# Dumps of the mixer's intermediate tensors (h, rmat, hs) to DRAM from the sync engine's queue

A Trainium2 kernel in raw Bass, reviewed for correctness before it was run.

## The reference

~~~python
import numpy as np
import jax
import jax.numpy as jnp
def _softmax(x, axis=-1):
    return jax.nn.softmax(x, axis=axis)
def _gelu(x):
    return jax.nn.gelu(x, approximate=True)
def _silu(x):
    return jax.nn.silu(x)
def _sigmoid(x):
    return jax.nn.sigmoid(x)
def _layernorm(x, axis=-1, eps=1e-05):
    m = jnp.mean(x, axis=axis, keepdims=True)
    v = jnp.var(x, axis=axis, keepdims=True)
    return (x - m) / jnp.sqrt(v + eps)
def _scatter_add(tgt, idx, src, axis=0):
    return tgt.at[idx].add(src)
def _segment_sum(src, seg, n):
    return jax.ops.segment_sum(src, seg, n)
kernel_name = 'mk_vit_tower_cls_d2_tok_img768_r4_66144b'
def setup_inputs(seed: int=0):
    np.random.seed(seed)
    _w = jnp.asarray
    def _rec_inputs():
        import jax
        import jax.numpy as jnp
        _rk = jax.random.key(seed)
        x = -0.00016672 + 0.999947 * jax.random.normal(jax.random.fold_in(_rk, 1), (32, 3, 64, 64), jnp.float32)
        cls_tok = 0.02 * jax.random.normal(jax.random.fold_in(_rk, 5), (1, 1, 192), jnp.float32)
        return (x, cls_tok)
    x, cls_tok = _rec_inputs()
    def _L0_tok_setup():
        import jax, jax.numpy as jnp
        import numpy as np
        PATCH = 16
        def _unfold_patches(x):
            B, C, H, W = x.shape
            gh, gw = (H // PATCH, W // PATCH)
            x = x.reshape(B, C, gh, PATCH, gw, PATCH)
            x = x.transpose(0, 2, 4, 1, 3, 5)
            return x.reshape(B, gh * gw, C * PATCH * PATCH)
        key = jax.random.key(seed)
        k1, k2, k3 = jax.random.split(key, 3)
        x = jax.random.normal(k1, (64, 3, 96, 96), dtype=jnp.float32)
        in_feat = 3 * PATCH * PATCH
        W = jax.random.normal(k2, (192, in_feat), dtype=jnp.float32) * (1.0 / np.sqrt(in_feat))
        b = jax.random.normal(k3, (192,), dtype=jnp.float32) * 0.01
        return {'x': x, 'W': W, 'b': b}
    _L0_tok_all = _L0_tok_setup()
    _L0_tok_in = {k: v for k, v in _L0_tok_all.items() if k in ('W', 'b')}
    del _L0_tok_all
    def _L0_attn_setup():
        import jax, jax.numpy as jnp
        import numpy as np
        B, N, C, H = (8, 256, 192, 12)
        D = C // H
        SCALE = D ** (-0.5)
        key = jax.random.key(seed)
        ks = jax.random.split(key, 5)
        s = lambda k, sh, fan: jax.random.normal(k, sh, jnp.float32) * fan ** (-0.5)
        return {'x': jax.random.normal(ks[0], (B, N, C), jnp.float32), 'w_qkv': s(ks[1], (C, 3 * C), C), 'b_qkv': jnp.zeros((3 * C,), jnp.float32), 'w_l': s(ks[2], (H, H), H), 'b_l': jnp.zeros((H,), jnp.float32), 'w_w': s(ks[3], (H, H), H), 'b_w': jnp.zeros((H,), jnp.float32), 'w_proj': s(ks[4], (C, C), C), 'b_proj': jnp.zeros((C,), jnp.float32)}
    _L0_attn_all = _L0_attn_setup()
    _L0_attn_in = {k: v for k, v in _L0_attn_all.items() if k in ('w_qkv', 'b_qkv', 'w_l', 'b_l', 'w_w', 'b_w', 'w_proj', 'b_proj')}
    del _L0_attn_all
    def _L0_ffn_setup():
        import jax, jax.numpy as jnp
        import numpy as np
        E = 16
        K = 4
        H = 192
        I = 384
        LIMIT = 7.0
        ALPHA = 1.702
        EPS = 1e-05
        def rmsnorm(x, scale):
            xf = x.astype(jnp.float32)
            inv = jax.lax.rsqrt(jnp.mean(xf * xf, axis=-1, keepdims=True) + EPS)
            return (xf * inv).astype(x.dtype) * scale
        def swiglu(x, limit=LIMIT, alpha=ALPHA):
            x_glu = x[..., ::2]
            x_lin = x[..., 1::2]
            x_glu = jnp.minimum(x_glu, limit)
            x_lin = jnp.clip(x_lin, -limit, limit)
            return x_glu * jax.nn.sigmoid(alpha * x_glu) * (x_lin + 1.0)
        key = jax.random.key(seed)
        ks = jax.random.split(key, 7)
        s = 0.02
        return {'x': jax.random.normal(ks[0], (2, 256, H), dtype=jnp.float32), 'norm_scale': jnp.ones((H,), dtype=jnp.float32), 'gate_w': jax.random.normal(ks[1], (E, H), dtype=jnp.float32) * s, 'gate_b': jnp.zeros((E,), dtype=jnp.float32), 'mlp1_w': jax.random.normal(ks[2], (E, 2 * I, H), dtype=jnp.float32) * s, 'mlp1_b': jax.random.normal(ks[3], (E, 2 * I), dtype=jnp.float32) * s, 'mlp2_w': jax.random.normal(ks[4], (E, H, I), dtype=jnp.float32) * s, 'mlp2_b': jax.random.normal(ks[5], (E, H), dtype=jnp.float32) * s}
    _L0_ffn_all = _L0_ffn_setup()
    _L0_ffn_in = {k: v for k, v in _L0_ffn_all.items() if k in ('norm_scale', 'gate_w', 'gate_b', 'mlp1_w', 'mlp1_b', 'mlp2_w', 'mlp2_b')}
    del _L0_ffn_all
    def _L1_attn_setup():
        import jax, jax.numpy as jnp
        import numpy as np
        B, S, D = (8, 1024, 192)
        NB = D // 3
        def _quat_rotate(h_blocks, biv):
            norm_b = jnp.maximum(jnp.linalg.norm(biv, axis=-1, keepdims=True), 1e-08)
            half = norm_b * 0.5
            w = jnp.cos(half)[..., 0]
            s = (jnp.sin(half) / norm_b)[..., 0]
            qx = s * biv[..., 2]
            qy = -s * biv[..., 1]
            qz = s * biv[..., 0]
            vx, vy, vz = (h_blocks[..., 0], h_blocks[..., 1], h_blocks[..., 2])
            tx = 2.0 * (qy * vz - qz * vy)
            ty = 2.0 * (qz * vx - qx * vz)
            tz = 2.0 * (qx * vy - qy * vx)
            rx = vx + w * tx + (qy * tz - qz * ty)
            ry = vy + w * ty + (qz * tx - qx * tz)
            rz = vz + w * tz + (qx * ty - qy * tx)
            return jnp.stack([rx, ry, rz], axis=-1)
        key = jax.random.key(seed)
        ks = jax.random.split(key, 6)
        x = jax.random.normal(ks[0], (B, S, D), jnp.float32)
        Wb = jax.random.normal(ks[1], (D, NB * 3), jnp.float32) * 0.02
        bb = jnp.zeros((NB * 3,), jnp.float32)
        Wd = jax.random.normal(ks[2], (D, 1), jnp.float32) * 0.02
        bd = jnp.full((1,), 1.4, jnp.float32)
        Wi = jax.random.normal(ks[3], (D, D), jnp.float32) * 0.02
        bi = jax.random.normal(ks[4], (D,), jnp.float32) * 0.02
        gamma = jnp.ones((D,), jnp.float32)
        beta = jnp.zeros((D,), jnp.float32)
        return dict(x=x, Wb=Wb, bb=bb, Wd=Wd, bd=bd, Wi=Wi, bi=bi, gamma=gamma, beta=beta)
    _L1_attn_all = _L1_attn_setup()
    _L1_attn_in = {k: v for k, v in _L1_attn_all.items() if k in ('Wb', 'bb', 'Wd', 'bd', 'Wi', 'bi', 'gamma', 'beta')}
    del _L1_attn_all
    def _L1_ffn_setup():
        import jax, jax.numpy as jnp
        import numpy as np
        D_MODEL = 192
        D_FF = 768
        NUM_EXPERTS = 8
        EXPERT_CAPACITY = 256
        key = jax.random.key(seed)
        k0, k1, k2, k3 = jax.random.split(key, 4)
        hidden_states = jax.random.normal(k0, (2, 256, D_MODEL), dtype=jnp.float32)
        router_w = jax.random.normal(k1, (D_MODEL, NUM_EXPERTS), dtype=jnp.float32) * D_MODEL ** (-0.5)
        wi = jax.random.normal(k2, (NUM_EXPERTS, D_MODEL, D_FF), dtype=jnp.float32) * D_MODEL ** (-0.5)
        wo = jax.random.normal(k3, (NUM_EXPERTS, D_FF, D_MODEL), dtype=jnp.float32) * D_FF ** (-0.5)
        return {'hidden_states': hidden_states, 'router_w': router_w, 'wi': wi, 'wo': wo}
    _L1_ffn_all = _L1_ffn_setup()
    _L1_ffn_in = {k: v for k, v in _L1_ffn_all.items() if k in ('router_w', 'wi', 'wo')}
    del _L1_ffn_all
    return {'x': x, 'cls_tok': cls_tok, 'L0_tok_W': _L0_tok_in['W'], 'L0_tok_b': _L0_tok_in['b'], 'L0_attn_w_qkv': _L0_attn_in['w_qkv'], 'L0_attn_b_qkv': _L0_attn_in['b_qkv'], 'L0_attn_w_l': _L0_attn_in['w_l'], 'L0_attn_b_l': _L0_attn_in['b_l'], 'L0_attn_w_w': _L0_attn_in['w_w'], 'L0_attn_b_w': _L0_attn_in['b_w'], 'L0_attn_w_proj': _L0_attn_in['w_proj'], 'L0_attn_b_proj': _L0_attn_in['b_proj'], 'L0_ffn_norm_scale': _L0_ffn_in['norm_scale'], 'L0_ffn_gate_w': _L0_ffn_in['gate_w'], 'L0_ffn_gate_b': _L0_ffn_in['gate_b'], 'L0_ffn_mlp1_w': _L0_ffn_in['mlp1_w'], 'L0_ffn_mlp1_b': _L0_ffn_in['mlp1_b'], 'L0_ffn_mlp2_w': _L0_ffn_in['mlp2_w'], 'L0_ffn_mlp2_b': _L0_ffn_in['mlp2_b'], 'L1_attn_Wb': _L1_attn_in['Wb'], 'L1_attn_bb': _L1_attn_in['bb'], 'L1_attn_Wd': _L1_attn_in['Wd'], 'L1_attn_bd': _L1_attn_in['bd'], 'L1_attn_Wi': _L1_attn_in['Wi'], 'L1_attn_bi': _L1_attn_in['bi'], 'L1_attn_gamma': _L1_attn_in['gamma'], 'L1_attn_beta': _L1_attn_in['beta'], 'L1_ffn_router_w': _L1_ffn_in['router_w'], 'L1_ffn_wi': _L1_ffn_in['wi'], 'L1_ffn_wo': _L1_ffn_in['wo']}
def reference(x, cls_tok, L0_tok_W, L0_tok_b, L0_attn_w_qkv, L0_attn_b_qkv, L0_attn_w_l, L0_attn_b_l, L0_attn_w_w, L0_attn_b_w, L0_attn_w_proj, L0_attn_b_proj, L0_ffn_norm_scale, L0_ffn_gate_w, L0_ffn_gate_b, L0_ffn_mlp1_w, L0_ffn_mlp1_b, L0_ffn_mlp2_w, L0_ffn_mlp2_b, L1_attn_Wb, L1_attn_bb, L1_attn_Wd, L1_attn_bd, L1_attn_Wi, L1_attn_bi, L1_attn_gamma, L1_attn_beta, L1_ffn_router_w, L1_ffn_wi, L1_ffn_wo):
    import jax
    import jax.numpy as jnp
    def _L0_tok_ref(x, W, b):
        import jax, jax.numpy as jnp
        import numpy as np
        PATCH = 16
        def _unfold_patches(x):
            B, C, H, W = x.shape
            gh, gw = (H // PATCH, W // PATCH)
            x = x.reshape(B, C, gh, PATCH, gw, PATCH)
            x = x.transpose(0, 2, 4, 1, 3, 5)
            return x.reshape(B, gh * gw, C * PATCH * PATCH)
        patches = _unfold_patches(x)
        return jnp.einsum('blk,ek->ble', patches, W) + b
    def _L0_attn_ref(x, w_qkv, b_qkv, w_l, b_l, w_w, b_w, w_proj, b_proj):
        import jax, jax.numpy as jnp
        import numpy as np
        B, N, C, H = (8, 256, 192, 12)
        D = C // H
        SCALE = D ** (-0.5)
        Bq, Nq, Cq = x.shape
        qkv = (x @ w_qkv + b_qkv).reshape(Bq, Nq, 3, H, D).transpose(2, 0, 3, 1, 4)
        q, k, v = (qkv[0] * SCALE, qkv[1], qkv[2])
        attn = jnp.einsum('bhnd,bhmd->bhnm', q, k)
        attn = jnp.einsum('bhnm,hg->bgnm', attn, w_l) + b_l[None, :, None, None]
        attn = jax.nn.softmax(attn, axis=-1)
        attn = jnp.einsum('bhnm,hg->bgnm', attn, w_w) + b_w[None, :, None, None]
        out = jnp.einsum('bhnm,bhmd->bnhd', attn, v).reshape(Bq, Nq, Cq)
        return out @ w_proj + b_proj
    def _L0_ffn_ref(x, norm_scale, gate_w, gate_b, mlp1_w, mlp1_b, mlp2_w, mlp2_b):
        import jax, jax.numpy as jnp
        import numpy as np
        E = 16
        K = 4
        H = 192
        I = 384
        LIMIT = 7.0
        ALPHA = 1.702
        EPS = 1e-05
        def rmsnorm(x, scale):
            xf = x.astype(jnp.float32)
            inv = jax.lax.rsqrt(jnp.mean(xf * xf, axis=-1, keepdims=True) + EPS)
            return (xf * inv).astype(x.dtype) * scale
        def swiglu(x, limit=LIMIT, alpha=ALPHA):
            x_glu = x[..., ::2]
            x_lin = x[..., 1::2]
            x_glu = jnp.minimum(x_glu, limit)
            x_lin = jnp.clip(x_lin, -limit, limit)
            return x_glu * jax.nn.sigmoid(alpha * x_glu) * (x_lin + 1.0)
        B, T, _ = x.shape
        t = rmsnorm(x, norm_scale)
        g = jnp.einsum('bth,eh->bte', t, gate_w) + gate_b
        top_vals, top_idx = jax.lax.top_k(g, K)
        route_w = jax.nn.softmax(top_vals, axis=-1)
        t_flat = t.reshape(B * T, H)
        idx_flat = top_idx.reshape(B * T, K)
        w_flat = route_w.reshape(B * T, K)
        onehot = jax.nn.one_hot(idx_flat, E, dtype=t_flat.dtype)
        comb = jnp.einsum('nke,nk->ne', onehot, w_flat)
        h = jnp.einsum('nh,ech->nec', t_flat, mlp1_w) + mlp1_b
        a = swiglu(h)
        y = jnp.einsum('nec,ehc->neh', a, mlp2_w) + mlp2_b
        out_flat = jnp.einsum('neh,ne->nh', y, comb)
        return x + out_flat.reshape(B, T, H)
    def _L1_attn_ref(x, Wb, bb, Wd, bd, Wi, bi, gamma, beta):
        import jax, jax.numpy as jnp
        import numpy as np
        B, S, D = (8, 1024, 192)
        NB = D // 3
        def _quat_rotate(h_blocks, biv):
            norm_b = jnp.maximum(jnp.linalg.norm(biv, axis=-1, keepdims=True), 1e-08)
            half = norm_b * 0.5
            w = jnp.cos(half)[..., 0]
            s = (jnp.sin(half) / norm_b)[..., 0]
            qx = s * biv[..., 2]
            qy = -s * biv[..., 1]
            qz = s * biv[..., 0]
            vx, vy, vz = (h_blocks[..., 0], h_blocks[..., 1], h_blocks[..., 2])
            tx = 2.0 * (qy * vz - qz * vy)
            ty = 2.0 * (qz * vx - qx * vz)
            tz = 2.0 * (qx * vy - qy * vx)
            rx = vx + w * tx + (qy * tz - qz * ty)
            ry = vy + w * ty + (qz * tx - qx * tz)
            rz = vz + w * tz + (qx * ty - qy * tx)
            return jnp.stack([rx, ry, rz], axis=-1)
        b, s, d = x.shape
        nb = d // 3
        biv = (x @ Wb + bb).reshape(b, s, nb, 3)
        dec = jax.nn.sigmoid(x @ Wd + bd)
        inj = x @ Wi + bi
        biv_t = jnp.swapaxes(biv, 0, 1)
        dec_t = jnp.swapaxes(dec, 0, 1)
        inj_t = jnp.swapaxes(inj, 0, 1)
        h0 = jnp.zeros((b, d), x.dtype)
        def step(h, ins):
            bv, dc, ij = ins
            rot = _quat_rotate(h.reshape(b, nb, 3), bv).reshape(b, d)
            h_next = dc * rot + ij
            return (h_next, h_next)
        _, hs = jax.lax.scan(step, h0, (biv_t, dec_t, inj_t))
        hs = jnp.swapaxes(hs, 0, 1)
        mu = jnp.mean(hs, axis=-1, keepdims=True)
        var = jnp.var(hs, axis=-1, keepdims=True)
        y = (hs - mu) / jnp.sqrt(var + 1e-05) * gamma + beta
        return y + x
    def _L1_ffn_ref(hidden_states, router_w, wi, wo):
        import jax, jax.numpy as jnp
        import numpy as np
        D_MODEL = 192
        D_FF = 768
        NUM_EXPERTS = 8
        EXPERT_CAPACITY = 256
        B, S, d = hidden_states.shape
        E = router_w.shape[1]
        x = hidden_states.reshape(-1, d)
        logits = x.astype(jnp.float32) @ router_w.astype(jnp.float32)
        probs = jax.nn.softmax(logits, axis=-1).astype(x.dtype)
        p = jnp.max(probs, axis=-1)
        e_idx = jnp.argmax(probs, axis=-1)
        mask = jax.nn.one_hot(e_idx, E, dtype=x.dtype)
        token_priority = jnp.cumsum(mask[:, None, :], axis=-2)[:, 0, :]
        mask = mask * (token_priority <= EXPERT_CAPACITY).astype(x.dtype)
        combine = mask * p[:, None]
        def body(acc, ew):
            Wi_e, Wo_e, w_e = ew
            h = jax.nn.relu(x @ Wi_e) @ Wo_e
            return (acc + w_e[:, None] * h, None)
        out, _ = jax.lax.scan(body, jnp.zeros_like(x), (wi, wo, combine.T))
        return out.reshape(B, S, d)
    h = _L0_tok_ref(x, L0_tok_W, L0_tok_b)
    h = jnp.concatenate([jnp.broadcast_to(cls_tok, (h.shape[0], 1, h.shape[2])), h], axis=1)
    h = h + _L0_attn_ref(_layernorm(h, axis=-1), L0_attn_w_qkv, L0_attn_b_qkv, L0_attn_w_l, L0_attn_b_l, L0_attn_w_w, L0_attn_b_w, L0_attn_w_proj, L0_attn_b_proj)
    h = h + _L0_ffn_ref(_layernorm(h, axis=-1), L0_ffn_norm_scale, L0_ffn_gate_w, L0_ffn_gate_b, L0_ffn_mlp1_w, L0_ffn_mlp1_b, L0_ffn_mlp2_w, L0_ffn_mlp2_b)
    h = h + _L1_attn_ref(_layernorm(h, axis=-1), L1_attn_Wb, L1_attn_bb, L1_attn_Wd, L1_attn_bd, L1_attn_Wi, L1_attn_bi, L1_attn_gamma, L1_attn_beta)
    h = h + _L1_ffn_ref(_layernorm(h, axis=-1), L1_ffn_router_w, L1_ffn_wi, L1_ffn_wo)
    return h
_drawn_inputs = setup_inputs
def setup_inputs(seed=0):
    import zlib
    import numpy as np
    out = dict(_drawn_inputs(seed))
    spreads = {'L0_attn_b_qkv': (0.0, 0.1),
     'L0_attn_b_l': (0.0, 0.8),
     'L0_attn_b_w': (0.0, 0.1),
     'L0_attn_b_proj': (0.0, 0.1),
     'L0_ffn_norm_scale': (1.0, 0.6),
     'L0_ffn_gate_b': (0.0, 0.711),
     'L1_attn_bb': (0.0, 0.1),
     'L1_attn_gamma': (1.0, 0.2),
     'L1_attn_beta': (0.0, 0.1)}
    factors = {'L0_ffn_gate_w': 3.778,
     'L0_ffn_mlp1_w': 3.262,
     'L0_ffn_mlp1_b': 8.0,
     'L0_ffn_mlp2_w': 3.211,
     'L0_ffn_mlp2_b': 8.0}
    for name, (base, spread) in spreads.items():
        noise = np.random.default_rng([zlib.crc32(name.encode()), seed]).standard_normal(out[name].shape)
        drawn = base * np.exp(spread * noise) if base else spread * noise
        out[name] = jnp.asarray(drawn.astype(out[name].dtype))
    for name, factor in factors.items():
        out[name] = (out[name] * factor).astype(out[name].dtype)
    return out
~~~

## The kernel before

This version passed the check below.

Parts that the change does not touch are left out, as marked.

~~~python
import math
from contextlib import ExitStack
import concourse.bass as bass
from concourse import mybir
F32 = mybir.dt.float32
F32R = mybir.dt.float32r
BF16 = mybir.dt.bfloat16
I32 = mybir.dt.int32
ALU = mybir.AluOpType
ACT = mybir.ActivationFunctionType
AX_X = mybir.AxisListType.X
IMAGES, PATCHES, DIM = 32, 16, 192
SEQ = PATCHES + 1
TOKENS = IMAGES * SEQ
IMG_TILE = 7
TILE = IMG_TILE * SEQ
NTILES = -(-IMAGES // IMG_TILE)
TILE_IMGS = [min(IMG_TILE, IMAGES - IMG_TILE * i) for i in range(NTILES)]
ROWS = [n * SEQ for n in TILE_IMGS]
HALF = TOKENS // 2
KA, KB = 128, DIM - 128
PIX = 768
PIXC = PIX // 128
HEADS, HDIM = 12, 16
HG = HEADS // 2
HROWS = HG * SEQ
HD = HG * HDIM
E0, F0, TOPK = 16, 384, 4
E1, F1 = 8, 768
BLOCKS = E1 + 1
ROW = DIM + 2
SORTED = [128] * (TOKENS // 128) + [TOKENS % 128]
# ... lines 33 to 35 left out
NBLK = DIM // 3
LIMIT = 7.0
EPS = 1e-5
PI = 3.14159265358979
TWO_PI_HI = 6.28125
TWO_PI_LO = 2 * PI - TWO_PI_HI
MAGIC = 12582912.0
# ... lines 43 to 55 left out
RW, RW_COLS = layout([
    ("ones", 128), ("bv", DIM), ("bw", HEADS * SEQ), ("b2", DIM)])
def build(nc, xp, tokw, rows, pk1, pk2, w0, w1, out):
    ctx = ExitStack()
    with ctx:
        def sb(name, shape, dt=F32, stack=ctx):
            return stack.enter_context(nc.sbuf_tensor(name, shape, dt))
        def sem(name):
            return ctx.enter_context(nc.semaphore(name))
        pk2_sb = sb("pk2_sb", [128, PK2_COLS])
        rows_sb = sb("rows_sb", [16, RW_COLS])
        ident = sb("ident", [128, 128])
        h = sb("h", [128, NTILES, ROW])
        xn = sb("xn", [128, NTILES, DIM])
        xw = sb("xw", [128, NTILES, DIM])
# ... lines 71 to 110 left out
        xa_hi, xb_hl = xs[:, 0, :], xs[:, 1, :]
        p2_hi = sb("p2_hi", [128, SPLIT2], F32R)
        p2_lo = sb("p2_lo", [128, SPLIT2], F32R)
        raw1 = [sb(f"raw1_{k}", [128, 2 * W1C]) for k in range(2)]
        raw2 = [sb(f"raw2_{k}", [128, W2C1]) for k in range(2)]
        w1_hi = [sb(f"w1_hi{k}", [128, 2 * W1C], F32R) for k in range(2)]
        w1_lo = [sb(f"w1_lo{k}", [128, 2 * W1C], F32R) for k in range(2)]
        early = ExitStack()
        pk1_sb = sb("pk1_sb", [128, PK1_COLS], stack=early)
        xp_sb = sb("xp_sb", [128, PIXC * TOKENS], stack=early)
        tokw_sb = sb("tokw_sb", [128, PIXC + 1, DIM], stack=early)
        q_sb = sb("q_sb", [128, 2, TOKENS], stack=early)
        bv_rows = sb("bv_rows", [128, DIM], stack=early)
        wq_hi = sb("wq_hi", [128, 2, 3 * DIM], F32R, stack=early)
        wq_lo = sb("wq_lo", [128, 2, 3 * DIM], F32R, stack=early)
        k_sb = sb("k_sb", [128, 2, TOKENS], stack=early)
        v_pad = sb("v_pad", [128, NTILES, HEADS, 32], stack=early)
        sco = sb("sco", [128, 4, HALF], stack=early)
        lg = sb("lg", [128, 4, HALF], stack=early)
        prob = sb("prob", [128, 4, HALF], stack=early)
        smax = sb("smax", [128, 4, IMAGES // 2], stack=early)
        ssum = sb("ssum", [128, 4, IMAGES // 2], stack=early)
        srec = sb("srec", [128, 4, IMAGES // 2], stack=early)
        lmix = sb("lmix", [128, 2, HG * 2, SEQ], stack=early)
        wmix = sb("wmix", [128, 2, HG * 2, SEQ], stack=early)
        abd = [sb(f"abd{k}", [128, HEADS, TILE], stack=early) for k in range(3)]
        qd = sb("qd", [128, 2, IMAGES, HROWS], stack=early)
        early.close()
        scan = ExitStack()
        bvec = sb("bvec", [128, 3, HALF], stack=scan)
        bsq = sb("bsq", [128, 3, HALF], stack=scan)
        bun = sb("bun", [128, 3, HALF], stack=scan)
        qv = sb("qv", [128, 3, HALF], stack=scan)
        dq = sb("dq", [128, 3, HALF], stack=scan)
        wq = sb("wq", [128, 3, HALF], stack=scan)
        qq = sb("qq", [128, 3, HALF], stack=scan)
        qx = sb("qx", [128, 3, HALF], stack=scan)
        dec = sb("dec", [128, HALF], stack=scan)
        norm = sb("norm", [128, HALF], stack=scan)
        rnorm = sb("rnorm", [128, HALF], stack=scan)
        half_ang = sb("half_ang", [128, HALF], stack=scan)
        turns = sb("turns", [128, HALF], stack=scan)
        habs = sb("habs", [128, HALF], stack=scan)
        sin_h = sb("sin_h", [128, HALF], stack=scan)
        cos_h = sb("cos_h", [128, HALF], stack=scan)
        rmat = sb("rmat", [128, SEQ, 3, 4, IMAGES // 2], stack=scan)
        hs = sb("hs", [128, SEQ, 4, IMAGES // 2], stack=scan)
        prod = sb("prod", [128, 3, 4, IMAGES // 2], stack=scan)
        hz = sb("hz", [128, 3, TOKENS], stack=scan)
        scan.close()
        late = ExitStack()
        hid_hi = [sb(f"hid_hi{k}", [128, C0, TOKENS], F32R, stack=late) for k in range(2)]
        hid_lo = [sb(f"hid_lo{k}", [128, C0, TOKENS], F32R, stack=late) for k in range(2)]
        w2_hi = [sb(f"w2_hi{k}", [128, 2 * W2C1], F32R, stack=late) for k in range(2)]
        lin = sb("lin", [128, C0, TOKENS], stack=late)
        gact = sb("gact", [128, C0, TOKENS], stack=late)
        comb_bc = sb("comb_bc", [128, E0, TOKENS], stack=late)
        late.close()
        last = ExitStack()
        sb("under", [128, 15360], stack=last)
        pick = sb("pick", [128, NTILES, TOKENS], F32R, stack=last)
        xcat = sb("xcat", [128, NTILES, 2 * DIM], F32R, stack=last)
        xsrt = sb("xsrt", [128, 3, TOKENS + HALF], F32R, stack=last)
        ysrt = sb("ysrt", [128, 2, TOKENS + HALF], stack=last)
        hsrt = sb("hsrt", [128, len(SORTED), ROW], stack=last)
        o_sb = sb("o_sb", [128, len(SORTED), DIM], stack=last)
        last.close()
        acc = gact
        rows_dram = nc.dram_tensor("rows_dram", (TOKENS, ROW), F32).ap()
        comb_dram = nc.dram_tensor("comb_dram", (E0, TOKENS), F32).ap()
        ps = ctx.enter_context(nc.psum_tensor("ps", [128, 8, 512], F32))
        def p1(name, r=128):
            a, n = PK1[name]
            return pk1_sb[0:r, a:a + n]
        def p2(name, r=128):
            a, n = PK2[name]
            return pk2_sb[0:r, a:a + n]
        def p2_parts(name):
            (a, n), (b, _) = PK2[name + "_a"], PK2[name + "_b"]
            o = PK2["wall_a"][0]
            return [t[:, c - o:c - o + n] for t in (p2_hi, p2_lo) for c in (a, b)]
        def rw(name, r=1):
            a, n = RW[name]
            return rows_sb[0:r, a:a + n]
        def tile_cols(i):
            return slice(TILE * i, TILE * i + ROWS[i])
        tokw_in, rows_in, pk1_in, pk2_in, ident_in = (sem(n) for n in ("tokw_in", "rows_in", "pk1_in", "pk2_in", "ident_in"))
        xp_in = [sem(f"xp_in{i}") for i in range(NTILES)]
        cleared = sem("cleared")
        tok_mm, dve_step = sem("tok_mm"), sem("dve_step")
        ln = [dict(mean=sem(f"ln{k}_mean"), sd=sem(f"ln{k}_sd"), xn=sem(f"ln{k}_xn")) for k in range(5)]
        tr = [dict(mm=sem(f"tr{k}_mm"), act=sem(f"tr{k}_act"), dve=sem(f"tr{k}_dve")) for k in range(5)]
        qk_mm, q_ready, k_ready, v_mm, v_ready = (sem(n) for n in ("qk_mm", "q_ready", "k_ready", "v_mm", "v_ready"))
        qd_ready, sc_mm, sco_ready, mixes_ready, lg_mm, lg_ready = (sem(n) for n in (
            "qd_ready", "sc_mm", "sco_ready", "mixes_ready", "lg_mm", "lg_ready"))
        lg_shift, exp_ready, prob_ready = (sem(n) for n in ("lg_shift", "exp_ready", "prob_ready"))
        mix_mm, abd_ready, abd_act, proj_mm = (
            sem(n) for n in ("mix_mm", "abd_ready", "abd_act", "proj_mm"))
        rms_sd, rms_rs, scaled_ready, t_ready = (sem(n) for n in ("rms_sd", "rms_rs", "scaled_ready", "t_ready"))
        wq_split, p2_split, v_out, qkv_in, bv_in = (sem(n) for n in ("wq_split", "p2_split", "v_out", "qkv_in", "bv_in"))
        rt = [dict(mm=sem(f"rt{k}_mm"), shift=sem(f"rt{k}_shift"), exp=sem(f"rt{k}_exp")) for k in range(2)]
        comb_ready = sem("comb_ready")
        b1_ready, hx_ready, hb_ready = (sem(n) for n in ("b1_ready", "hx_ready", "hb_ready"))
        ct_mm, ct_ready, acc_ready, ot_mm = (sem(n) for n in ("ct_mm", "ct_ready", "acc_ready", "ot_mm"))
        comb_out, bc_mm = sem("comb_out"), sem("bc_mm")
        comb_in = [sem(f"comb_in{k}") for k in range(3)]
        moe = [dict(raw1=[sem(f"m{k}_raw1_{j}") for j in range(2)], raw2=[sem(f"m{k}_raw2_{j}") for j in range(2)],
                    **{n: sem(f"m{k}_{n}") for n in names})
               for k, names in enumerate((
                   ("w1_hi", "w1_lo", "w2_hi", "w2_lo", "up", "gact", "lin", "scaled", "clamp", "aval", "hid_hi", "hid_lo", "down"),
                   ("w1_hi", "w1_lo", "w2_hi", "w2_lo", "up", "hid_hi", "hid_lo", "down", "y_act", "y_dve")))]
        wall_mm, bvec_ready, dec_ready, inj_ready = (sem(n) for n in ("wall_mm", "bvec_ready", "dec_ready", "inj_ready"))
        nsq_ready, norm_ready, ang_ready, sin_ready = (
            sem(n) for n in ("nsq_ready", "norm_ready", "ang_ready", "sin_ready"))
        scan_step = [sem(f"scan_step{k}") for k in range(2)]
        base2_ready, hz_act, hz_dve, ht_mm, ht_ready = (
            sem(n) for n in ("base2_ready", "hz_act", "hz_dve", "ht_mm", "ht_ready"))
        cat_hi, cat_lo, hot_ready, count_mm, count_out, place_mm, pick_ready, sort_mm, xs_act, xs_dve = (
            sem(n) for n in ("cat_hi", "cat_lo", "hot_ready", "count_mm", "count_out", "place_mm", "pick_ready", "sort_mm",
                             "xs_act", "xs_dve"))
        offs_ready, row_ready, rows_out, hs_in, o_ready, pool_step = (
            sem(n) for n in ("offs_ready", "row_ready", "rows_out", "hs_in", "o_ready", "pool_step"))
        stored = sem("stored")
        SORT_BANKS = ((0, 1, 2), (3, 4, 5))
        COUNT_BANK, PLACE_BANK = 3, 7
        UP_BANKS = (0, 1, 2, 6)
        Y_BANKS = ((4, 5), (3, 7))
        FINAL_BANKS = (0, 1, 2, 6, 3)
        ACC_BANKS = (0, 1, 2, 3)
        OUT_BANKS = (4, 5, 6, 7, 0)
        QUARTERS = (0, 2, 1, 3)
        CLEARED = 12
        SCORE_BANKS = (5, 6, 7, 0)
        MIXED_BANKS = (1, 2, 3, 4)
        HEADS_BANKS = (5, 6, 7, 3, 4)
        ATTEND_BANKS = (0, 1, 2, 3, 4)
        PROJ_BANKS = (5, 6, 7, 0, 1)
        TURN_BANKS = {0: (0, 1, 2, 3, 4), 2: (2, 3, 4, 5, 6), 3: (1, 2, 3, 4, 5), 4: (5, 6, 7, 0, 1)}
        QKV_AT = slice(PK1["wqkv_a"][0], PK1["wqkv_b"][0] + 3 * DIM)
        QKV_TAIL = slice(PK1["wqkv_b"][0], QKV_AT.stop)
        SPLIT2_TAIL = slice(PK2["wall_b"][0], PK2_COLS)
        GATE_MAX = LIMIT / (1.0 + math.exp(-1.702 * LIMIT))
        LAYERS = [
            dict(E=E0, C=C0, W2=W2C0, dram=w0, s=moe[0]),
            dict(E=E1, C=C1, W2=W2C1, dram=w1, s=moe[1]),
        ]
        def periods(eng, n_experts, period, ahead=2):
            period(0, 0, 0, 0, True, True)
            period(1, 1, 0, 1, True, True)
            with eng.Fori(0, n_experts // 2 - 2) as i:
                period(2 * i + 2, 0, i + 1, 2, True, True)
                period(2 * i + 3, 1, i + 1, 2, True, True)
            period(n_experts - 2, 0, n_experts // 2 - 1, 2, True, ahead == 1)
            period(n_experts - 1, 1, n_experts // 2 - 1, 2, True, False)
            period(n_experts, 0, n_experts // 2, 2, False, False)
        block = ctx.enter_context(nc.Block())
        @block.sync
        def _(sp):
            sp.dma_start(tokw_sb[:], tokw.rearrange("p (c d) -> p c d", d=DIM)).then_inc(tokw_in, 16)
            for i in range(NTILES):
                cols = slice(PIXC * TILE * i, PIXC * (TILE * i + ROWS[i]))
                sp.dma_start(xp_sb[:, cols], xp[:, cols]).then_inc(xp_in[i], 16)
            sp.dma_start(pk1_sb[:, QKV_AT.start:QKV_TAIL.start], pk1[:, QKV_AT.start:QKV_TAIL.start]).then_inc(qkv_in, 16)
            for half in (slice(0, KB), slice(KB, 128)):
                sp.dma_start(pk1_sb[half, QKV_TAIL], pk1[0:KB, QKV_TAIL]).then_inc(qkv_in, 16)
            sp.dma_start(pk1_sb[:, QKV_AT.stop:PK1_COLS], pk1[:, QKV_AT.stop:PK1_COLS]).then_inc(pk1_in, 16)
            sp.dma_start(bv_rows[:], rows[0:1, RW["bv"][0]:RW["bv"][0] + DIM].partition_broadcast(128)).then_inc(bv_in, 16)
            sp.dma_start(rows_sb[:], rows).then_inc(rows_in, 16)
            sp.dma_start(wmix[HROWS:HROWS + 1, 0].rearrange("p g n -> p (g n)"),
                         rows[0:1, RW["bw"][0]:RW["bw"][0] + HEADS * SEQ]).then_inc(rows_in, 16)
            sp.dma_start(pk2_sb[:, 0:SPLIT2_TAIL.start], pk2[:, 0:SPLIT2_TAIL.start]).then_inc(pk2_in, 16)
            for half in (slice(0, KB), slice(KB, 128)):
                sp.dma_start(pk2_sb[half, SPLIT2_TAIL], pk2[0:KB, SPLIT2_TAIL]).then_inc(pk2_in, 16)
            def load1(layer, dram, e, k):
                sp.dma_start(raw1[k][:], dram[bass.ds(e, 1), :, 0:2 * W1C].rearrange("a p c -> (a p) c"))\
                  .then_inc(layer["s"]["raw1"][k], 16)
            def load2(layer, dram, e, k):
                n = layer["W2"]
                sp.dma_start(raw2[k][:, 0:n], dram[bass.ds(e, 1), :, 2 * W1C:2 * W1C + n].rearrange("a p c -> (a p) c"))\
                  .then_inc(layer["s"]["raw2"][k], 16)
            for n, layer in enumerate(LAYERS):
                s = layer["s"]
                for k in range(2):
                    if n:
                        sp.wait_ge(LAYERS[0]["s"]["w1_hi"], 2 * (E0 - 1 + k))
                        sp.wait_ge(LAYERS[0]["s"]["w1_lo"], 2 * (E0 - 1 + k))
                    load1(layer, layer["dram"], k, k)
                    if n:
                        sp.wait_ge(LAYERS[0]["s"]["w2_hi"], E0 - 1 + k)
                        sp.wait_ge(LAYERS[0]["s"]["w2_lo"], 2 * (E0 - 1 + k))
                    load2(layer, layer["dram"], k, k)
                if n == 0:
                    with sp.Fori(0, E0 // 2 - 1) as i:
                        for k in range(2):
                            sp.wait_ge(s["w1_hi"], 4 * i + 2 * k + 2)
                            sp.wait_ge(s["w1_lo"], 4 * i + 2 * k + 2)
                            load1(layer, layer["dram"], 2 * i + 2 + k, k)
                            sp.wait_ge(s["w2_hi"], 2 * i + k + 1)
                            sp.wait_ge(s["w2_lo"], 4 * i + 2 * k + 2)
                            load2(layer, layer["dram"], 2 * i + 2 + k, k)
            for b in range(2, BLOCKS):
                e, k = b, b % 2
                if b == E1:
                    sp.wait_ge(offs_ready, 3)
                    e = sp.value_load(offs[0:1, E1 + 1:E1 + 2], min_val=0, max_val=E1 - 1)
                sp.wait_ge(s["w1_hi"], 2 * b - 2)
                sp.wait_ge(s["w1_lo"], 2 * b - 2)
                load1(LAYERS[1], w1, e, k)
                sp.wait_ge(s["w2_hi"], 2 * b - 2)
                sp.wait_ge(s["w2_lo"], 4 * b - 4)
                load2(LAYERS[1], w1, e, k)
            sp.wait_ge(stored, 16 * len(SORTED))
        @block.scalar
        def _(act):
            act.dma_start(ident[:], pk1[:, 0:128]).then_inc(ident_in, 16)
            def root(k, i):
                r = ROWS[i]
                act.wait_ge(ln[k]["mean"], i + 1)
                if k == 0 and i == 0:
                    act.wait_ge(cleared, CLEARED)
                act.activation(sd[0:r, i:i + 1], mv[0:r, i, 1:2], ACT.Sqrt, bias=eps_t[0:r, :]).then_inc(ln[k]["sd"], 1)
            def high_turned(k, i):
                act.wait_ge(tr[k]["mm"], i + 1)
                act.activation(xs[:, :, tile_cols(i)], ps[:, TURN_BANKS[k][i], 0:256].rearrange("p (c t) -> p c t", c=2)
                               [:, :, 0:ROWS[i]], ACT.Copy).then_inc(tr[k]["act"], 1)
            def split_w1(layer, e, k, pair, reused):
                s = layer["s"]
                act.wait_ge(s["raw1"][k], 16 * pair + 16)
                if reused:
                    act.wait_ge(s["up"], 6 * e - 6)
                for a in (0, W1C):
                    act.activation(w1_hi[k][:, a:a + W1C], raw1[k][:, a:a + W1C], ACT.Copy).then_inc(s["w1_hi"], 1)
            root(0, 0)
            root(0, 1)
            root(0, 2)
            high_turned(0, 0)
            root(0, 3)
            high_turned(0, 1)
            act.wait_ge(qkv_in, 48)
            act.activation(wq_hi[:].rearrange("p c n -> p (c n)"), pk1_sb[:, QKV_AT], ACT.Copy).then_inc(wq_split, 1)
            root(0, 4)
            high_turned(0, 2)
            high_turned(0, 3)
            high_turned(0, 4)
            act.wait_ge(pk1_in, 16)
            for c in range(2):
                act.wait_ge(qk_mm, 2 * c + 2)
                act.activation(k_sb[0:HD, c, :].rearrange("p (a b) -> p a b", a=2), ps[0:HD, 4 * c + 2:4 * c + 4, 0:HALF],
                               ACT.Identity, bias=p1("bqk")[0:HD, 2 + c:3 + c]).then_inc(k_ready, 1)
            for i, r in enumerate(ROWS):
                act.wait_ge(v_mm, i + 1)
                act.activation(v_pad[0:r, i].rearrange("p (q o) (k d) -> p q (o k) d", o=2, k=2)[:, :, 0:4:3, :],
                               ps[0:r, i, 0:DIM].rearrange("p (q o d) -> p q o d", o=2, d=HDIM), ACT.Copy).then_inc(v_out, 1)
            split_w1(LAYERS[0], 0, 0, 0, False)
            split_w1(LAYERS[0], 1, 1, 0, False)
            def scores_out(n):
                act.wait_ge(sc_mm, n + 1)
                act.activation(sco[0:HROWS, QUARTERS[n], :], ps[0:HROWS, SCORE_BANKS[n], 0:HALF], ACT.Copy)\
                   .then_inc(sco_ready, 1)
            def mixed_out(n):
                act.wait_ge(lg_mm, n + 1)
                at = QUARTERS[n]
                act.activation(lg[0:HROWS, at, :], ps[0:HROWS, MIXED_BANKS[n], 0:HALF], ACT.Identity,
                               bias=p1("bl")[0:HROWS, at // 2:at // 2 + 1]).then_inc(lg_ready, 1)
            def exp_scores(n):
                act.wait_ge(lg_shift, n + 1)
                act.activation(prob[0:HROWS, QUARTERS[n], :], lg[0:HROWS, QUARTERS[n], :], ACT.Exp).then_inc(exp_ready, 1)
            def spread(i):
                r, ni = ROWS[i], TILE_IMGS[i]
                act.wait_ge(mix_mm, i + 1)
                if i >= 3:
                    act.wait_ge(tr[1]["mm"], i - 2)
                for b in range(ni):
                    ins = act.activation(abd[i % 3][0:r, :, b * SEQ:(b + 1) * SEQ],
                                         ps[0:r, HEADS_BANKS[i], 0:HEADS * SEQ].rearrange("p (g n) -> p g n", n=SEQ),
                                         ACT.Copy, scale=p1("mask", r)[:, b:b + 1])
                ins.then_inc(abd_act, 1)
            def attended_out(i):
                act.wait_ge(tr[1]["mm"], i + 1)
                act.activation(xt[:, 0, tile_cols(i)], ps[:, ATTEND_BANKS[i], 0:ROWS[i]], ACT.Copy).then_inc(tr[1]["act"], 1)
            scores_out(0)
            scores_out(1)
            scores_out(2)
            mixed_out(0)
            mixed_out(1)
            exp_scores(0)
            exp_scores(1)
            act.wait_ge(pk2_in, 48)
            act.activation(p2_hi[:], pk2_sb[:, PK2["wall_a"][0]:PK2_COLS], ACT.Copy).then_inc(p2_split, 1)
            scores_out(3)
            mixed_out(2)
            mixed_out(3)
            exp_scores(2)
            exp_scores(3)
            spread(1)
            attended_out(0)
            attended_out(1)
            spread(3)
            attended_out(2)
            def rms_root(i):
                r = ROWS[i]
                act.wait_ge(ln[1]["mean"], i + 1)
                act.activation(rms[0:r, i:i + 1], mv[0:r, i, 1:2], ACT.Sqrt, scale=1.0 + EPS, bias=eps2_t[0:r, :])\
                   .then_inc(rms_sd, 1)
            def rms_scaled(i):
                r = ROWS[i]
                act.wait_ge(rms_rs, i + 1)
                act.wait_ge(scaled_ready, i + 1)
                act.activation(xw[0:r, i, :], xw[0:r, i, :], ACT.Copy, scale=rrms[0:r, i:i + 1]).then_inc(t_ready, 1)
            attended_out(3)
            rms_root(0)
            attended_out(4)
            rms_scaled(0)
            rms_root(1)
            rms_scaled(1)
            rms_root(2)
            high_turned(2, 0)
            rms_scaled(2)
            rms_root(3)
            high_turned(2, 1)
            rms_scaled(3)
            rms_root(4)
            high_turned(2, 2)
            rms_scaled(4)
            high_turned(2, 3)
            act.wait_ge(ln[1]["mean"], NTILES)
            act.activation(sd[:], mv[:, :, 1], ACT.Sqrt, bias=eps_col).then_inc(ln[1]["sd"], 1)
            high_turned(2, 4)
            def exps(k, E):
                act.wait_ge(rt[k]["shift"], 1)
                act.activation((comb if k else gexp)[:, :, 0:E], gexp[:, :, 0:E], ACT.Exp).then_inc(rt[k]["exp"], 1)
            def period0(p, k, pair, age, has_up, has_next):
                layer, s = LAYERS[0], moe[0]
                def gated(c):
                    act.wait_ge(s["up"], 6 * p + 2 * c + 1)
                    if age:
                        act.wait_ge(s["aval"], C0 * p - C0 + c + 1)
                    act.activation(gact[:, c, :].rearrange("p (a b) -> p a b", a=2), ps[:, 4:6, 0:HALF],
                                   ACT.Gelu_apprx_sigmoid, bias=b1x[:, bass.ds(6 * p + c, 1)]).then_inc(s["gact"], 1)
                def linear(c, e, old):
                    act.wait_ge(s["up"], 6 * e + 2 * c + 2)
                    if old:
                        act.wait_ge(s["hid_lo"], C0 * e - C0 + c + 1)
                    act.activation(lin[:, c, :].rearrange("p (a b) -> p a b", a=2), ps[:, 6:8, 0:HALF],
                                   ACT.Identity, bias=b1x[:, bass.ds(6 * e + 3 + c, 1)]).then_inc(s["lin"], 1)
                def high(c, e, old):
                    act.wait_ge(s["aval"], C0 * e + c + 1)
                    if old:
                        act.wait_ge(s["down"], 6 * e - 6 + 2 * c + 2)
                    act.activation(hid_hi[0][:, c, :], lin[:, c, :], ACT.Copy).then_inc(s["hid_hi"], 1)
                def split_w1_half(a):
                    n = moe[0 if has_next else 1]
                    act.wait_ge(n["raw1"][1 - k], 16 * (pair + k) + 16 if has_next else 16)
                    act.wait_ge(s["up"], 6 * p)
                    act.activation(w1_hi[1 - k][:, a:a + W1C], raw1[1 - k][:, a:a + W1C], ACT.Copy).then_inc(n["w1_hi"], 1)
                def split_w2_whole():
                    act.wait_ge(s["raw2"][k], 16 * pair + 16)
                    if age > 1:
                        act.wait_ge(s["down"], 6 * p - 6)
                    act.activation(w2_hi[k][:, 0:2 * W2C0].rearrange("p (c d) -> p c d", c=C0)[:, :, 0:DIM],
                                   raw2[k][:, 0:W2C0].rearrange("p (c d) -> p c d", d=DIM), ACT.Copy).then_inc(s["w2_hi"], 1)
                if age:
                    linear(2, p - 1, age > 1)
                    high(1, p - 1, age > 1)
                if has_up:
                    gated(0)
                    if age:
                        split_w1_half(0)
                    linear(0, p, age > 0)
                if age:
                    high(2, p - 1, age > 1)
                if not has_up:
                    split_w1_half(0)
                    split_w1_half(W1C)
                if has_up:
                    gated(1)
                    if age:
                        split_w1_half(W1C)
                    linear(1, p, age > 0)
                    if age == 0:
                        gated(2)
                        split_w2_whole()
                        high(0, p, age > 0)
                    else:
                        high(0, p, age > 0)
                        gated(2)
                        split_w2_whole()
            exps(0, E0)
            periods(act, E0, period0, 1)
            act.wait_ge(moe[0]["down"], 6 * E0)
            act.activation(acc[:, 0, :].rearrange("p (a b) -> p a b", a=2), ps[:, 0:2, 0:HALF], ACT.Copy).then_inc(acc_ready, 1)
            for i in range(NTILES):
                root(2, i)
                if i >= 2:
                    high_turned(3, i - 2)
            high_turned(3, 3)
            high_turned(3, 4)
            def wall_out(func, dst, n, half):
                bank, a = 2 * (n // 2) + half, 64 * (n % 2)
                act.wait_ge(wall_mm, bank // 2 + 1)
                return act.activation(dst, ps[a:a + 64, bank, 0:HALF], func, bias=p2("ball")[a:a + 64, n:n + 1])
# ... lines 512 to 521 left out
            for half in range(2):
                for c in range(2):
                    bank, a, o = 4 + half, 64 * c, 64 * half
                    act.wait_ge(wall_mm, bank // 2 + 1)
                    act.activation(rmat[o:o + 64, :, c, 3, :].rearrange("p t b -> p b t"),
                                   ps[a:a + 64, bank, 0:HALF].rearrange(halves, t=SEQ), ACT.Identity,
                                   bias=p2("ball")[a:a + 64, 4 + c:5 + c]).then_inc(inj_ready, 1)
            act.wait_ge(wall_mm, 4)
            for half in range(2):
                act.activation(rmat[64 * half:64 * half + 64, :, 2, 3, :].rearrange("p t b -> p b t"),
                               ps[0:64, 6 + half, 0:HALF].rearrange(halves, t=SEQ), ACT.Identity,
                               bias=p2("ball")[0:64, 6:7]).then_inc(inj_ready, 1)
            for chain in range(2):
                act.wait_ge(scan_step[chain], 2 * SEQ - 2)
            act.wait_ge(hx_ready, NTILES + 1)
            for c in range(3):
                act.activation(hz[0:64, c, 0:HALF].rearrange(halves, t=SEQ),
                               hs[0:64, :, c, :].rearrange("p t b -> p b t"), ACT.Copy).then_inc(hz_act, 1)
            for i, r in enumerate(ROWS):
                act.wait_ge(ht_mm, i + 1)
# ... lines 542 to 610 left out
        def _(pool):
# ... lines 612 to 667 left out
            for i, r in enumerate(ROWS):
                pool.tensor_tensor(h[0:r, i, 0:DIM], h[0:r, i, 0:DIM], xn[0:r, i, :], ALU.add).then_inc(hx_ready, 1)
                pool.wait_ge(hx_ready, NTILES + 2 + i)
                pool.tensor_tensor(h[0:r, i, 0:DIM], h[0:r, i, 0:DIM], p2("beta", r), ALU.add).then_inc(base2_ready, 1)
            pool.wait_ge(row_ready, 2)
            for i, r in enumerate(ROWS):
                pool.indirect_dma_start(rows_dram[:, :], bass.IndirectOffsetOnAxis(ap=place_i[0:r, i:i + 1], axis=0),
                                        h[0:r, i, :], None).then_inc(rows_out, 16)
            pool.wait_ge(rows_out, 16 * NTILES)
# ... lines 677 to 680 left out
            for c, m in enumerate(SORTED):
                pool.wait_ge(o_ready, c + 1)
                pool.indirect_dma_start(out[:, :], bass.IndirectOffsetOnAxis(ap=hsrt[0:m, c, DIM + 1:DIM + 2].bitcast(I32), axis=0),
                                        o_sb[0:m, c, :], None).then_inc(stored, 16)
        @block.vector
        def _(dve):
# ... lines 687 to 974 left out
            layer_norm(2, 3, h, combined)
            mark(dve.memset(hs[:, :, 3, :], 1.0))
            for c in range(3):
                bank, a = 2 * (c // 2) + 1, 64 * (c % 2)
# ... lines 979 to 1012 left out
            def entry(o, c):
                return rmat[:, :, o, c, :].rearrange("p t b -> p b t")
            def by_image(ap):
                return ap.rearrange("p (b t) -> p b t", t=SEQ)
            for o, (a, b) in enumerate(((1, 2), (2, 0), (0, 1))):
                mark(dve.tensor_tensor(entry(o, o), by_image(bsq[:, a, :]), by_image(qq[:, b, :]), ALU.subtract))
# ... lines 1019 to 1021 left out
            dve.wait_ge(inj_ready, 6)
            then(dve.tensor_copy(hs[:, 0, 0:3, :], rmat[:, 0, :, 3, :]))
            QI = IMAGES // 4
            for t in range(1, SEQ):
                for chain in range(2):
                    im = slice(chain * QI, (chain + 1) * QI)
                    if t > 1:
                        dve.wait_ge(scan_step[chain], 2 * t - 2)
                    dve.tensor_tensor(prod[:, :, :, im], rmat[:, t, :, :, im], hs[:, t - 1, :, im].unsqueeze(1)
                                      .to_broadcast([128, 3, 4, QI]), ALU.mult).then_inc(scan_step[chain], 1)
                for chain in range(2):
                    im = slice(chain * QI, (chain + 1) * QI)
                    dve.wait_ge(scan_step[chain], 2 * t - 1)
                    dve.tensor_reduce(hs[:, t, 0:3, im], prod[:, :, :, im].rearrange("p o c b -> p o b c"), AX_X, ALU.add)\
                       .then_inc(scan_step[chain], 1)
            for chain in range(2):
                dve.wait_ge(scan_step[chain], 2 * SEQ - 2)
            dve.wait_ge(hx_ready, NTILES + 1)
            for c in range(3):
                dve.tensor_copy(by_image(hz[64:128, c, HALF:TOKENS]), hs[64:128, :, c, :].rearrange("p t b -> p b t"))\
                   .then_inc(hz_dve, 1)
            for i, r in enumerate(ROWS):
# ... lines 1044 to 1050 left out
            def summed(i):
                r = ROWS[i]
                dve.wait_ge(base2_ready, i + 1)
                dve.wait_ge(t_ready, NTILES + i + 1)
                then(dve.scalar_tensor_tensor(h[0:r, i, 0:DIM], xw[0:r, i, :], rstd3[0:r, i:i + 1], h[0:r, i, 0:DIM], ALU.mult, ALU.add))
# ... lines 1056 to 1474 left out
def lay_out(a):
# ... lines 1476 to 1529 left out
    def expert_blocks(first, second):
        E, C = first.shape[0], second.shape[1] // 128
# ... lines 1532 to 1538 left out
def kernel(**inputs):
# ... lines 1540 to 1544 left out
    for name, v in lay_out({k: np.asarray(v) for k, v in inputs.items()}).items():
        v = np.ascontiguousarray(v)
        arrays[f"in_{name}"] = v
        args.append(nc.dram_tensor(f"in_{name}", v.shape, mybir.dt.from_np(v.dtype), kind="ExternalInput").ap())
    args.append(nc.dram_tensor("out_rows", (TOKENS, DIM), F32, kind="ExternalOutput").ap())
# ... lines 1550 to 1553 left out
~~~

## The change

The change adds three DRAM scratch tensors and has the sync engine copy intermediates of the second mixer into them: the residual rows `h`, the recurrence matrices `rmat` and the scan states `hs`. Each copy is placed behind a semaphore that says the tensor has been produced. The copies sit between the preload of the last layer's first two experts and the loop that loads the remaining blocks. The kernel's own computation and its output are left as they were.

~~~diff
--- before.py
+++ after.py
@@ -307,8 +307,19 @@
                             load1(layer, layer["dram"], 2 * i + 2 + k, k)
                             sp.wait_ge(s["w2_hi"], 2 * i + k + 1)
                             sp.wait_ge(s["w2_lo"], 4 * i + 2 * k + 2)
                             load2(layer, layer["dram"], 2 * i + 2 + k, k)
+            dbg1 = nc.dram_tensor("dbg1", (128, NTILES*ROW), F32).ap()
+            dbg2 = nc.dram_tensor("dbg2", (128, 4*SEQ*16), F32).ap()
+            dbg3 = nc.dram_tensor("dbg3", (128, SEQ*3*4*16), F32).ap()
+            dbs = sem("dbs")
+            sp.wait_ge(base2_ready, NTILES)
+            sp.dma_start(dbg1, h[:].rearrange("p a b -> p (a b)")).then_inc(dbs,16)
+            sp.wait_ge(scan_step[0], 1)
+            sp.dma_start(dbg3, rmat[:].rearrange("p t o c b -> p (t o c b)")).then_inc(dbs,16)
+            for chain in range(2):
+                sp.wait_ge(scan_step[chain], 2 * SEQ - 2)
+            sp.dma_start(dbg2, hs[:].rearrange("p t c b -> p (t c b)")).then_inc(dbs,16)
             for b in range(2, BLOCKS):
                 e, k = b, b % 2
                 if b == E1:
                     sp.wait_ge(offs_ready, 3)
~~~

## The check

The check is the build for the chip, then a run in the instruction-level simulator with its race detector on. The run must end, and the outputs must be finite and agree with the reference within bounds. The ways it can end:

A. it passes
B. a data race: two accesses to the same memory (SBUF, PSUM or DRAM) that nothing orders, a PSUM bank conflict among them
C. a semaphore race: a wait that different increments can meet, or an increment or clear that is not ordered with a wait and can change what the wait sees
D. deadlock or hang: instructions wait on each other for ever, whether the build finds the cycle, the simulator stops, or the run times out
E. NaN or inf turns up in an output or on the way
F. wrong values: finite, but they differ from the reference by more than the check allows
G. a read of memory that was never written or still holds another tile's data, or an access out of bounds
H. the build refuses the kernel: no space, an operand or instruction that the hardware rules do not allow, or a check of the builder such as low-precision accumulation
I. the chip stops the program with an error

## The review, before the run

The change adds only reads of SBUF and writes to fresh DRAM. The risks are therefore a later writer that overtakes a dump, bytes of a dumped tensor that were never written, and a stalled sync queue.

**`h` into `dbg1` (least trusted).**
- `sp.wait_ge(base2_ready, NTILES)` orders the dump after the five pool adds, each of which does `.then_inc(base2_ready, 1)`. The read-after-write side is closed for columns 0 to 191.
- The write-after-read side is open. `summed(i)` on the vector engine waits for `base2_ready >= i + 1` and `t_ready >= NTILES + i + 1`. It then writes `h[0:r, i, 0:DIM]` in place through `scalar_tensor_tensor`.
- The dump and `summed` are both released by `base2_ready`, and no edge runs from the end of the dump to the write.
- The dump's only signal is `dbs`. Its three increments of 16 are waited on by nobody in the diff, and the semaphore did not exist before.
- Later waits of the sync engine do not help, because it never waits on `dbs` and issuing is not completion. The Trainium skill, "DMA: Bandwidth & Descriptors", says that only the full completion increment shows the data has landed.
- In time, the pool adds probably finish during the 16-step scan, so the copy may well be over before `summed` starts. That is timing and not an ordering edge.
- The dump takes all `ROW` = 194 columns. The last two travel with each row to `rows_dram` under `row_ready`. Column 193 is used as the token index, and column 192 is presumably the routing weight, which would be written after `summed`. Such a write also has no order against the dump.

**Unwritten bytes of `h`.**
- `ROWS` is 119, 119, 119, 119, 68, and visible code touches only `h[0:r, i, ...]`. `h[:]` covers 128 partitions, so 9 rows of each full tile and 60 of the last may be unwritten, as may column 192.
- The twelve `cleared` operations are not shown and might cover `h`. If not, the copy reads bytes that were never written. That reaches no output, but a check on reads or on values in transit could object before the race appears.

**`rmat` into `dbg3`.**
- `scan_step[0] >= 1` comes from the first product. The vector engine issues it after `inj_ready >= 6` and after the matrix entries are built, so the contents are complete, and nothing writes `rmat` during the scan.
- Its bytes are reused. With `HALF` = 272, eight 3264-byte and eight 1088-byte buffers precede `rmat` in the `scan` stack, so it spans 34816 to 47872 bytes from the stack base.
- In `late`, the four `hid_*` buffers end at 26112. The two `w2_hi` buffers then reach about 44544, taking `W2C1` as 6*192. The last layer's `w2_hi` splits can overwrite `rmat`, and they too never wait for `dbs`.

**`hs` into `dbg2`.**
- Each chain makes 16 products and 16 reductions, so 32 increments meet `2 * SEQ - 2` = 32 exactly. Column 3 is memset to 1.0, so every element is written.
- The later scan consumers only read `hs`. The 61440-byte `under` pad keeps the `last` buffers off the scan region, which ends at 59520.

**Hang.** The sync queue now stops until the scan ends. Experts 0 and 1 of the last layer are already loaded. Blocks from 2 onward need that layer's splits, and nothing in the scan needs them. No cycle found.

**Shapes and build.** 5*194 = 970, 4*17*16 = 1088 and 17*3*4*16 = 3264 match the rearranged tiles. The dtype is F32 on both sides, and internal DRAM tensors are already used this way. The visible semaphores number about 152, so one more should fit within the 256 on the core, of which some are reserved.

**Semaphore meaning.** `base2_ready` and `scan_step` each have one producing engine in the visible code. `dbs` has no wait, so its shared increments cannot be mistaken for one another.

**Numerics.** The output arithmetic is unchanged.

Chances: A 9%, B 62%, C 3%, D 2%, E 9%, F 1%, G 11%, H 2%, I 1%.

Forecast: B.

## The result

The version failed with a data race.

~~~text
RaceCondition: Single-core race (core 0)
WRITE(h) without proper synchronization with prior op READ(h) that updates dbs to 16, but this WRITE only waited on dbs >= 0. The prior op is SDMA packets on HWDGE queue of SP (qSPDynamicHW) engines 0,1,2,3,4,5,6,7,8,9,10,11,12,13,14,15 (#52 on engine 0).
Prior Instruction I-134 :  SP DMACopy wait:S[base2_ready]>=5 out=[dt.float32@dbg1_set:[[970, 128], [1, 970]]] in=[dt.float32@h_set:[[970, 128], [1, 970]]] queue=qSPDynamicHW mode=Copy oob_is_err=True cce_op=AluOpType.bypass single_packet=False ant_dge_precooked=True  update:S[dbs]+=16
Current Instruction I-2166 : DVE TensorScalarPtr wait:S[t_ready]>=6 out=[dt.float32@h_set:[[970, 119], [1, 192]]] in=[dt.float32@xw_set:[[960, 119], [1, 192]], dt.float32@rstd3_set:[[5, 119], [1, 1]], dt.float32@h_set:[[970, 119], [1, 192]]] op0=AluOpType.mult reverse0=False op1=AluOpType.add reverse1=False apply_transpose=False is_tensor_scalar_addr=False is_scalar_tensor_tensor=True is_tensor_tensor_scan=False negate_second_output=False  update:S[dve_step]++1
~~~

## The repair

A later version passed the same check. Against the failing version:

~~~diff
--- before.py
+++ after.py
@@ -225,18 +225,19 @@
         scan_step = [sem(f"scan_step{k}") for k in range(2)]
         base2_ready, hz_act, hz_dve, ht_mm, ht_ready = (
             sem(n) for n in ("base2_ready", "hz_act", "hz_dve", "ht_mm", "ht_ready"))
         cat_hi, cat_lo, hot_ready, count_mm, count_out, place_mm, pick_ready, sort_mm, xs_act, xs_dve = (
             sem(n) for n in ("cat_hi", "cat_lo", "hot_ready", "count_mm", "count_out", "place_mm", "pick_ready", "sort_mm",
                              "xs_act", "xs_dve"))
         offs_ready, row_ready, rows_out, hs_in, o_ready, pool_step = (
             sem(n) for n in ("offs_ready", "row_ready", "rows_out", "hs_in", "o_ready", "pool_step"))
         stored = sem("stored")
+        dbs, dbq = sem("dbs"), sem("dbq")
         SORT_BANKS = ((0, 1, 2), (3, 4, 5))
         COUNT_BANK, PLACE_BANK = 3, 7
         UP_BANKS = (0, 1, 2, 6)
         Y_BANKS = ((4, 5), (3, 7))
         FINAL_BANKS = (0, 1, 2, 6, 3)
         ACC_BANKS = (0, 1, 2, 3)
         OUT_BANKS = (4, 5, 6, 7, 0)
         QUARTERS = (0, 2, 1, 3)
         CLEARED = 12
@@ -305,22 +306,21 @@
                             sp.wait_ge(s["w1_hi"], 4 * i + 2 * k + 2)
                             sp.wait_ge(s["w1_lo"], 4 * i + 2 * k + 2)
                             load1(layer, layer["dram"], 2 * i + 2 + k, k)
                             sp.wait_ge(s["w2_hi"], 2 * i + k + 1)
                             sp.wait_ge(s["w2_lo"], 4 * i + 2 * k + 2)
                             load2(layer, layer["dram"], 2 * i + 2 + k, k)
             dbg1 = nc.dram_tensor("dbg1", (128, NTILES*ROW), F32).ap()
             dbg2 = nc.dram_tensor("dbg2", (128, 4*SEQ*16), F32).ap()
             dbg3 = nc.dram_tensor("dbg3", (128, SEQ*3*4*16), F32).ap()
-            dbs = sem("dbs")
             sp.wait_ge(base2_ready, NTILES)
             sp.dma_start(dbg1, h[:].rearrange("p a b -> p (a b)")).then_inc(dbs,16)
-            sp.wait_ge(scan_step[0], 1)
+            sp.wait_ge(dbq, 1)
             sp.dma_start(dbg3, rmat[:].rearrange("p t o c b -> p (t o c b)")).then_inc(dbs,16)
             for chain in range(2):
                 sp.wait_ge(scan_step[chain], 2 * SEQ - 2)
             sp.dma_start(dbg2, hs[:].rearrange("p t c b -> p (t c b)")).then_inc(dbs,16)
             for b in range(2, BLOCKS):
                 e, k = b, b % 2
                 if b == E1:
                     sp.wait_ge(offs_ready, 3)
                     e = sp.value_load(offs[0:1, E1 + 1:E1 + 2], min_val=0, max_val=E1 - 1)
@@ -1026,18 +1026,21 @@
             def by_image(ap):
                 return ap.rearrange("p (b t) -> p b t", t=SEQ)
             for o, (a, b) in enumerate(((1, 2), (2, 0), (0, 1))):
                 mark(dve.tensor_tensor(entry(o, o), by_image(bsq[:, a, :]), by_image(qq[:, b, :]), ALU.subtract))
             for o, c, pair, w, op in ((0, 1, 0, 2, ALU.subtract), (0, 2, 2, 1, ALU.add), (1, 0, 0, 2, ALU.add),
                                       (1, 2, 1, 0, ALU.subtract), (2, 0, 2, 1, ALU.subtract), (2, 1, 1, 0, ALU.add)):
                 mark(dve.tensor_tensor(entry(o, c), by_image(qx[:, pair, :]), by_image(wq[:, w, :]), op))
             dve.wait_ge(inj_ready, 6)
             then(dve.tensor_copy(hs[:, 0, 0:3, :], rmat[:, 0, :, 3, :]))
+            dve.wait_ge(dve_step, own[0])
+            dve.memset(at_col[:], 0.0).then_inc(dbq, 1)
+            dve.wait_ge(dbs, 32)
             QI = IMAGES // 4
             for t in range(1, SEQ):
                 for chain in range(2):
                     im = slice(chain * QI, (chain + 1) * QI)
                     if t > 1:
                         dve.wait_ge(scan_step[chain], 2 * t - 2)
                     dve.tensor_tensor(prod[:, :, :, im], rmat[:, t, :, :, im], hs[:, t - 1, :, im].unsqueeze(1)
                                       .to_broadcast([128, 3, 4, QI]), ALU.mult).then_inc(scan_step[chain], 1)
                 for chain in range(2):
~~~

## Which parts matter

Each of these was run through the same check:

- only the part of the repair at lines 234 to 234 (from `SORT_BANKS = ((0, 1, 2), (3, 4, 5))`) of the failing version: was refused by the build ("AssertionError: semaphore name "dbs" already allocated /   line 1562, in kernel: build(nc, *args) /   line 268, in build: @block.sync")
- the repair without its part at lines 314 to 317 (from `dbs = sem("dbs")`) of the failing version: was refused by the build ("AssertionError: semaphore name "dbs" already allocated /   line 1565, in kernel: build(nc, *args) /   line 268, in build: @block.sync")
- the repair without its part at lines 1035 to 1035 (from `QI = IMAGES // 4`) of the failing version: failed with a data race, as before

## Why

The race is between the first dump and the residual add that follows the scan.

**The two accesses.** The sync engine waits on `sp.wait_ge(base2_ready, NTILES)`. It then issues `sp.dma_start(dbg1, h[:].rearrange("p a b -> p (a b)")).then_inc(dbs,16)`, which reads all 970 columns of `h` on 128 partitions. The vector engine later runs `summed(i)`, which writes `h[0:r, i, 0:DIM]` in place. The reported write waits for `t_ready>=6`. Since `summed(i)` waits for `NTILES + i + 1` and `NTILES` is 5, this is `summed(0)`. Its shape agrees: 119 partitions by 192 columns.

**Why nothing orders them.** `summed(0)` needs `base2_ready >= 1` and `t_ready >= 6`. The dump needs `base2_ready >= 5`. Neither wait says that the dump has finished reading. The dump's own signal of that is `dbs`, and no engine in the failing version's change waits on it. The tool puts it the same way: the read "updates dbs to 16, but this WRITE only waited on dbs >= 0".

**What the repair does.** The line that supplies the order is `dve.wait_ge(dbs, 32)`, placed on the vector engine before the scan.
- The `h` dump and the `rmat` dump each add 16, so 32 means that both have landed in full.
- The third dump cannot make up the count. It waits for `scan_step` to reach 32 on both chains, and those increments come after the new wait.
- `summed` follows in the vector engine's program order, so every `summed` write now comes after the dump's completion. This is a cure and not a silenced check.

**The supporting lines.** With the vector engine held before the scan, the old `sp.wait_ge(scan_step[0], 1)` would close a cycle. In vector code order the `dbs` wait precedes the first `scan_step` increment. In sync code order the `scan_step` wait precedes the second `dbs` increment. The vector engine would wait for 32 with `dbs` at 16, and the sync engine would wait for a product not yet issued (not run). Replacing that wait with `sp.wait_ge(dbq, 1)` avoids this. `dve.wait_ge(dve_step, own[0])` followed by the `at_col` memset raises `dbq` once `dve_step` has reached `own[0]`, which appears to be the count of the earlier vector work (the lines that keep `own` are not printed). The memset is a carrier for the increment.

Hoisting `dbs, dbq = sem("dbs"), sem("dbq")` orders nothing. It makes the names visible to both engine bodies and forces the removal of the local `dbs = sem("dbs")`.

**What the part runs decide.** The repair without its vector part failed "with a data race, as before", so that part is necessary. The other two partial runs stopped at the build with the duplicate name `dbs`. They test neither the hoist as ordering nor the change from `scan_step[0]` to `dbq`.

**Not settled.** The failing run reports one pair. Whether the `rmat` dump also raced with later users of its bytes is not shown. In the repaired version it too is covered by the count of 32 before the scan. The `hs` dump is still awaited by nobody, and the repaired version passes. Whether `wait_ge(dbs, 16)` alone, with the old `scan_step` wait kept, would pass is not run.

## On a chip

The missing order is real on a chip, because the Trainium skill page "DMA: Bandwidth & Descriptors" makes the full completion increment the only sign that a transfer has landed, so `summed` could change rows of `h` before or while the dump reads them. By the visible code the harm from this pair would be confined to `dbg1`, which could hold a mixture of old and new rows, since a read does not alter `h` and no visible line reads `dbg1`. Whether the two overlap in time is not shown.

## The review in hindsight

The review was right and named the reported pair. The deciding step was to ask who writes `h` after the dump rather than whether the dump starts late enough: "no edge runs from the end of the dump to the write", followed by the observation that the increments of `dbs` "are waited on by nobody in the diff".

Its remark that the copy "may well be over before `summed` starts" was rightly set aside as timing. It could have added that `summed(0)` needs only `base2_ready >= 1` while the dump needs 5, so `base2_ready` does not even place the start of the dump before that write.

The suspicion about unwritten bytes of `h` is answered, as far as the check goes, by the repaired version: it still copies the whole of `h` and passes. Which lines write all those bytes is not shown. The suspicion about later users of the bytes of `rmat` is neither confirmed nor refuted by the runs shown.

## What to carry to other kernels

A dump or debug copy is a reader like any other: waiting until its source is ready closes only one side, and each later compute write of those bytes must also be ordered after the copy's completion, for instance by a wait on its semaphore in the writer or ahead of it. A `then_inc` on a semaphore that no engine waits on orders nothing. When such a wait is added, check that the copies it counts do not themselves wait on work placed behind it, and that a later copy on the same semaphore cannot make up the count.
